# A change to a kernel

A Trainium2 kernel in raw Bass. Each change is traced through the code before it is run; then its result is given, and at the end why.

## The inputs

From the reference program:

~~~python
kernel_name = 'mk_metaformer_d2_conv_nchw128_r4_d44d09'
~~~

The reference program's inputs, by name, type and shape:

~~~text
x: float32 [8, 32, 24, 24]
L0_conv_W_trans: float32 [96, 32]
L0_ffn_gate_w: float32 [16, 32]
L0_ffn_gate_b: float32 [16]
L0_ffn_weight1: float32 [16, 33, 128]
L0_ffn_weight2: float32 [16, 129, 32]
L1_conv_Wconv: float32 [32, 32]
L1_conv_bconv: float32 [32]
L1_conv_Wa: float32 [81, 81]
L1_conv_ba: float32 [81]
L1_conv_Wb: float32 [81, 81]
L1_conv_bb: float32 [81]
L1_conv_Wc: float32 [81, 81]
L1_conv_bc: float32 [81]
L1_ffn_ffn_w1: float32 [33, 19, 32, 128]
L1_ffn_ffn_b1: float32 [33, 19, 128]
L1_ffn_ffn_w2: float32 [33, 19, 128, 32]
L1_ffn_ffn_b2: float32 [33, 19, 32]
L1_ffn_wq: float32 [33, 19, 32, 32]
L1_ffn_wk: float32 [33, 19, 32, 32]
L1_ffn_wv: float32 [33, 19, 32, 32]
L1_ffn_wo: float32 [33, 19, 32, 32]
L1_ffn_attn_mask: bool [33, 19]
L1_ffn_ffn_mask: bool [33, 19]
~~~

## The kernel

This version passes the check below. Parts that the changes do not touch are left out, as marked.

~~~python
from contextlib import ExitStack
import concourse.bass as bass
import numpy as np
from concourse import mybir
B, C, HH, WW = 8, 32, 24, 24
S = HH * WW
P = 128
TB = P // C
T = B // TB
HS = S // 2
HEADS, HD, NBR = 4, C // 4, 9
PW = WW + 2
QS = S // 4
TRI = 3
E_, H1, K_ = 16, 128, 8
SC_, NCH = 96, S // 96
FULL, TAIL = S // P, S % P
R, NP = 9, 3
R2, NPT = R * R, NP * NP
RV = HH // NP
V2 = RV * RV
BAND = NP * V2
GRP = P // NPT
NGRP = -(-B * C // GRP)
GW = GRP * NPT
ALL = NGRP - 1
END = B * C - ALL * GRP
GW_END = END * NPT
NB_, NOPS = 33, 19
# ... lines 30 to 71 left out
def metaformer(nc, x, L0_conv_W_trans, L0_ffn_gate_w, L0_ffn_gate_b, L0_ffn_weight1, L0_ffn_weight2,
# ... lines 73 to 78 left out
    with ctx:
        def sb(name, shape, dt=f32):
            return ctx.enter_context(nc.sbuf_tensor(name, shape, dt))
        def sem(name):
            return ctx.enter_context(nc.semaphore(name))
        cst = sb("cst", [P, NCST])
        def con(name, rows=P, first=0):
            return cst[first:first + rows, OFF[name][0]:OFF[name][1]]
        idn = con("idn")
        prods = sb("prods", [P, T, NBR + 1, S])
        x_in = prods[:, :, NBR, :]
        xs = [None] + [sb(f"x{i}", [P, T, S]) for i in (1, 2, 3)]
        sq = sb("sq", [P, T, S])
        xc = sb("xc", [P, T, S])
        std = sb("std", [P, QS])
        rstd = sb("rstd", [P, QS])
# ... lines 95 to 105 left out
        attn = sb("attn", [P, NBR, QS])
        smax2 = sb("smax2", [P, 2, QS])
        smax = sb("smax", [P, QS])
        srec = sb("srec", [P, QS])
# ... lines 110 to 116 stand in the diff
        ntop = sb("ntop", [P, 1])
        psum_ = sb("psum_", [P, 1])
        prec = sb("prec", [P, 1])
        yT = sb("yT", [P, FULL + 1, T, P])
        pickT = sb("pickT", [P, FULL + 1, P])
        pool_bd = sb("pool_bd", [P, TB, TB * B])
        ew1 = sb("ew1", [P, TB, H1])
        eb1 = sb("eb1", [E_, H1])
        ew2 = sb("ew2", [P, E_, 2, C])
        eb2 = sb("eb2", [E_, 2, C])
        ew2_sum = sb("ew2_sum", [P, E_])
        eb2_sum = sb("eb2_sum", [E_, 1])
        hid_x = sb("hid_x", [H1, E_, 32])
        eout_bd = sb("eout_bd", [P, 2, B, C])
# ... lines 131 to 142 left out
        x3b = sb("x3b", [P, T, S])
        fw1 = sb("fw1", [P, H1])
        fw2 = sb("fw2", [H1, C])
        fb1 = sb("fb1", [H1, 1])
        fb2 = sb("fb2", [P, 1])
        fb2_row = sb("fb2_row", [1, C])
        one = sb("one", [1, 1])
        tok_h = sb("tok_h", [H1, 1])
        token = sb("token", [1, C])
        relu_h = prods[:, 0, 0:B, :]
# ... lines 153 to 158 left out
        both = sb("both", [1, NB_ * NOPS])
# ... lines 160 to 185 left out
        PS = ctx.enter_context(nc.psum_tensor("PS", [P, 8, 512], f32))
        x_ld = [sem(f"x_ld{i}") for i in range(3)]
        c0_in, c1_in, c2_in, gb_ld, w_ld, wconv_ld, ew_ld, mask_ld, out_st = (
            sem(n) for n in ("c0_in", "c1_in", "c2_in", "gb_ld", "w_ld", "wconv_ld", "ew_ld", "mask_ld", "out_st"))
        border0, sq_set, eps_set, bd_zero, xT_ones, code_st = (
            sem(n) for n in ("border0", "sq_set", "eps_set", "bd_zero", "xT_ones", "code_st"))
        wT_done, wT_copied, mab_done, mab_copied = (
            sem(n) for n in ("wT_done", "wT_copied", "mab_done", "mab_copied"))
        xc_rdy, xc_copied, sq_rdy, var_rdy, std_rdy, rstd_rdy, rwide_rdy, y_rdy = (
            sem(n) for n in ("xc_rdy", "xc_copied", "sq_rdy", "var_rdy", "std_rdy", "rstd_rdy", "rwide_rdy", "y_rdy"))
        qkv_done, qkv_rdy, prod_rdy, gprod_rdy, score_rdy, smax_rdy, sdiff_rdy, sexp_rdy, ssum_rdy = (
            sem(n) for n in ("qkv_done", "qkv_rdy", "prod_rdy", "gprod_rdy", "score_rdy", "smax_rdy", "sdiff_rdy", "sexp_rdy",
                             "ssum_rdy"))
        srec_rdy, norm_dve, norm_pool, spread_rdy, tap_rdy, padd_rdy, vadd_rdy = (
# ... lines 200 to 208 stand in the diff
        eo_done, eobd_rdy, scat_done, ewc_sum, ewc_rdy, scat_copied = (
            sem(n) for n in ("eo_done", "eobd_rdy", "scat_done", "ewc_sum", "ewc_rdy", "scat_copied"))
        pT_done, xT_rdy, u_done, u_rdy, gram_done, gram_rdy, cval_rdy, yv_done, yv_rdy, back_done = (
            sem(n) for n in ("pT_done", "xT_rdy", "u_done", "u_rdy", "gram_done", "gram_rdy", "cval_rdy", "yv_done",
                             "yv_rdy", "back_done"))
        late_rdy, next_rdy, h_upd, row_done, ctl_step, ctrl_rdy, fw_ld, aw_ld = (
# ... lines 215 to 222 stand in the diff
        def half(t, first=0, step=2):
            return PS[:, first + step * t:first + step * t + 2, 0:HS]
        def quarters(a, t):
            return a[:, t, 0:S].rearrange("p (q s) -> p q s", q=4)
        def wide(t, first):
# ... lines 228 to 234 stand in the diff
            return a.rearrange("p (r i c j) -> p i j r c", r=RV, i=NP, c=RV)[:, i, :, :, :]
        def band(first, i):
            return PS[:, first + i // 2, (i % 2) * BAND:(i % 2 + 1) * BAND].rearrange("p (j r c) -> p j r c", j=NP, r=RV)
# ... lines 238 to 245 left out
        QKV = [(0, 0, 0), (1, 0, 2), (0, 1, 4), (1, 1, 6), (2, 0, 0), (2, 1, 4)]
# ... lines 247 to 252 left out
        GROUPS = T * NBR // TRI
        def ring(p):
            return RING[p % len(RING)]
        def taps(a, t, q, dy):
# ... lines 257 to 272 stand in the diff
        FW_DMAS = 16 * 2
        ADVE_R = 1 + B * ADVE_B
        def pool_src(j, e):
            a = PS[j * C:(j + 1) * C, 3, 0:T * E_ * TB].rearrange("c (t g e b) -> c e b g t", t=T, b=TB, e=TB)
# ... lines 277 to 283 left out
        def hid_cells():
            a = hid_x[:, 0, 0:B]
            return bass.AP(a.tensor, a.offset, [a.ap[0], [TB * 32, TB], [32 + B, TB], [1, B]])
        def flat2(a):
            return a.rearrange("p (g s) -> p g s", g=2)
        x_sem = (None, x1_rdy, x2_rdy, x3_rdy)
        y_sem = (y_rdy, y_rdy, y_rdy, h_upd)
        def pair(i):
            return min(2, NPT - 2 * i)
# ... lines 293 to 300 left out
        def wait_for(eng, signal, value):
            eng.wait_ge(signal, value)
            if not isinstance(value, int):
                eng.sem_inc(waited, 1)
# ... lines 305 to 314 left out
        def _(sp):
# ... lines 316 to 326 left out
            for i, (w, b) in enumerate(((L1_conv_Wa, L1_conv_ba), (L1_conv_Wb, L1_conv_bb), (L1_conv_Wc, L1_conv_bc))):
                dst = (wa, wb, wc)[i]
# ... lines 329 to 372 left out
        def _(pool):
# ... lines 374 to 460 left out
            nc.gpsimd.tensor_tensor(bits, bits, anyf[:, :], ALU.mult).then_inc(code_st, 1)
            pool.wait_ge(code_st, 7)
            nc.gpsimd.tensor_scalar(bits, bits, float(NONE), None, ALU.add).then_inc(code_st, 1)
            x2_sum()
            for t in range(T):
                pool.wait_ge(h_upd, t + 1)
# ... lines 467 to 469 left out
        def _(pe):
            def keep_clock(n, bank):
                for i in range(n):
                    nc.tensor.matmul(PS[:, bank, 0:HS], sq[:, 0, 0:P], sq[:, 0, 0:HS], start=True, stop=True)
# ... lines 474 to 478 left out
            def variances(i):
                mean = con("mean").rearrange("p (t m) -> p t m", t=T)
                for t in range(T):
                    for q in range(4):
                        if q % 2 == 0:
                            pe.wait_ge(sq_rdy, 2 * (T * i + t) + q // 2 + 1)
                        last = nc.tensor.matmul(PS[32 * q:32 * q + 32, VB[i], 0:QS], mean[:, t, :], sq[:, t, q * QS:(q + 1) * QS],
                                                start=(t == 0), stop=(t == T - 1), skip_group_check=True)
                last.then_inc(var_rdy, 1)
                if i != 2:
                    keep_clock(2, VB[i] + 1)
            def widen(i):
                pe.wait_ge(rstd_rdy, i + 1)
                for t in range(T):
                    for q in range(4):
# ... lines 494 to 499 stand in the diff
                variances(i)
                widen(i)
            pe.wait_ge(sq_set, 1)
            keep_clock(3, 7)
# ... lines 504 to 507 left out
            pe.wait_ge(xc_copied, 1)
            nc.tensor.transpose(PS[0:C, 0, WT:WT + 96], w_nat[:, :], idn[0:96, 0:96])
            nc.tensor.transpose(PS[0:C, 0, WG:WG + E_], gw_nat[:, :], idn[0:E_, 0:E_])
            nc.tensor.transpose(PS[0:C, 0, WG + E_:WG + E_ + C], wc_nat[:, :], idn[0:C, 0:C]).then_inc(wT_done, 1)
# ... lines 512 to 514 left out
            def qkv_product(i):
                w, t, bank = QKV[i]
# ... lines 517 to 519 left out
                if i == 1:
                    pe.wait_ge(xc_copied, T)
# ... lines 522 to 552 left out
            def sums(m):
                pe.wait_ge(sexp_rdy, m + 1)
                for n in range(m * TRI, (m + 1) * TRI):
                    last = nc.tensor.matmul(PS[:, SUM_BANK, 0:QS], idn, att[:, n, :], start=(n == 0), stop=(n == NBR - 1),
                                            skip_group_check=True)
                if m == NBR // TRI - 1:
                    last.then_inc(ssum_rdy, 1)
# ... lines 560 to 567 left out
            def spreads(g):
                t, m = divmod(g, NBR // TRI)
                pe.wait_ge(*((norm_dve, 1) if m == 0 else (norm_pool, m)))
                for h in range(2):
                    if g >= 2 or g + h == 2:
                        pe.wait_ge(tap_rdy, 4 * g - 2)
                    for q in (2 * h, 2 * h + 1):
                        last = nc.tensor.matmul(PS[:, ring(2 * g + h)[q % 2], 0:TRI * QS], band_of(t, q),
                                                attn[32 * q:32 * q + 32, m * TRI:(m + 1) * TRI, :], start=True, stop=True)
# ... lines 577 to 587 stand in the diff
            add_tap(2)
            spreads(2)
            pe.wait_ge(padd_rdy, 1)
# ... lines 591 to 606 left out
            pe.wait_ge(padd_rdy, 8)
            add_tap(15)
            pe.wait_ge(vadd_rdy, 1)
# ... lines 610 to 615 stand in the diff
                for g in range(2):
                    last = nc.tensor.matmul(PS[:, g, 0:HS], gate_bd[:, t, :], cut(y, t)[:, g, :],
                                            start=(t == 0), stop=(t == T - 1), skip_group_check=True)
            last.then_inc(logit_done, 1)
            for c in range(FULL + 1):
                w = P if c < FULL else TAIL
                for t in range(T):
                    last = nc.tensor.transpose(PS[0:w, 4 + c // 2, ((c % 2) * T + t) * P:((c % 2) * T + t + 1) * P],
# ... lines 624 to 634 stand in the diff
            pe.wait_ge(yT_rdy, 3)
            for t in range(T):
                for c in range(FULL + 1):
                    w = P if c < FULL else TAIL
                    pe.wait_ge(pickT_rdy, 1 + c // FULL)
                    last = nc.tensor.matmul(PS[:, 3, 64 * t:64 * t + 64], yT[0:w, c, t, :],
# ... lines 641 to 650 stand in the diff
                                            patches(pick, i), start=(kind == 0), stop=True, skip_group_check=True)
                    if kind == 1 and i > 0:
                        last.then_inc(xc_rdy, 1)
# ... lines 654 to 676 stand in the diff
            pe.wait_ge(eobd_rdy, 1)
            scatter(0, 1)
            scatter(1, 1)
            variances(2)
            pe.wait_ge(eobd_rdy, 2)
            pe.wait_ge(xc_copied, 2 * T + 1)
            scatter(0, 0)
            widen(2)
            pe.wait_ge(xc_copied, 2 * T + 2)
            scatter(1, 0)
            def pixels_out(i):
                if i < T:
                    pe.wait_ge(scat_copied, i + 1)
# ... lines 690 to 702 stand in the diff
            for i in range(1, PAIRS):
                pixels_out(i)
                mab_product(i - 1)
# ... lines 706 to 737 left out
            yv_quad(0)
            gram_quad(3)
            yv_quad(1)
# ... lines 741 to 746 stand in the diff
                for p in range(NPT):
                    last = nc.tensor.transpose(PS[:, BACK_BANK[t] + p // 6, (p % 6) * V2:(p % 6 + 1) * V2],
                                               yv3[:, p, t * P:(t + 1) * P], idn[0:V2, 0:V2])
                last.then_inc(back_done, 1)
            def first_token(h_, bank):
                nc.tensor.transpose(PS[0:1, bank, 0:C], h_[0:C, 0, 0:1], idn[0:C, 0:C]).then_inc(row_done, 1)
# ... lines 753 to 756 left out
            variances(3)
            pe.wait_ge(ctl_step, 2)
            cr = pe.alloc_register("pe_code")
# ... lines 760 to 793 stand in the diff
            keep_clock(1, 1)
            pe.wait_ge(xc_copied, 4 * T)
            with pe.While(lambda: pe.snap(cr) < NONE):
                c_ = pe.snap(cr, min_val=0, max_val=4 * NB_ * NOPS - 1)
                with pe.If((c_ & 2) > 0):
                    na = pe.snap(runs_a, min_val=0, max_val=NB_)
                    wait_for(pe, aw_ld, na * 64 + 64)
# ... lines 801 to 829 left out
                    pe.reg_add(runs_a, runs_a, 1)
                with pe.If((c_ & 1) > 0):
                    na = pe.snap(runs_a, min_val=0, max_val=NB_)
# ... lines 833 to 847 stand in the diff
                with pe.If((c_ & 1) < 1):
                    na = pe.snap(runs_a, min_val=0, max_val=NB_)
                    nf = pe.snap(runs_f, min_val=0, max_val=NB_)
                    wait_for(pe, h_upd, na * T + nf * T + T)
# ... lines 852 to 857 left out
        def _(act):
            act.dma_start(cst[:, 0:OFF["mean"][0]], consts[:, 0:OFF["mean"][0]]).then_inc(c0_in, 16)
            act.dma_start(x_in[:, 1, :], x[TB:B].rearrange("b c h w -> (b c) (h w)")).then_inc(x_ld[2], 16)
            def layernorm(i, eps):
# ... lines 862 to 866 left out
                def keep(t):
# ... lines 868 to 873 left out
                    last.then_inc(xc_copied, 1)
# ... lines 875 to 887 left out
            def qkv_out(i):
                w, t, bank = QKV[i]
                act.wait_ge(qkv_done, i + 1)
                src = PS[:, bank:bank + 2, 0:HS]
                if w == 0:
                    nc.scalar.copy(cut(q_sb, t), src).then_inc(qkv_rdy, 1)
                else:
                    nc.scalar.copy(inner((kpad, vpad)[w - 1], t), rows24(src)).then_inc(qkv_rdy, 1)
# ... lines 896 to 900 left out
            nc.scalar.copy(wcT[0:V2 + 1, :].rearrange("k (r c) -> k r c", r=RV),
                           PS[0:V2 + 1, 7, P:P + R2].rearrange("k (r c) -> k r c", r=R)[:, 0:RV, 0:RV]).then_inc(mab_copied, 1)
            qkv_out(5)
            for m in range(NBR // TRI):
                act.wait_ge(sdiff_rdy, m + 1)
                nc.scalar.activation(att[:, m * TRI:(m + 1) * TRI, :], att[:, m * TRI:(m + 1) * TRI, :], ACT.Exp,
                                     scale=HD ** -0.5).then_inc(sexp_rdy, 1)
# ... lines 908 to 910 left out
            act.wait_ge(logit_done, 1)
            act.wait_ge(gb_ld, 16)
            nc.scalar.activation(logit[:, :].rearrange("p (g s) -> p g s", g=2), PS[:, 0:2, 0:HS], ACT.Identity,
                                 bias=gb[:, :]).then_inc(logit_rdy, 1)
# ... lines 915 to 920 stand in the diff
                nc.scalar.copy(yT[0:w, c:c + n, :, :].rearrange("k c t p -> k (c t p)"), PS[0:w, 4 + c // 2, 0:n * T * P]).then_inc(yT_rdy, 1)
            load_table(ACT.Gelu)
            act.wait_ge(pool_done, 1)
            act.wait_ge(border0, 1)
            for j in (2, 3):
                for e in range(TB):
# ... lines 927 to 933 stand in the diff
                act.wait_ge(scat_done, t + 1)
                for g in range(2):
                    src, px = piece(2, t, g)
                    last = nc.scalar.copy(xs[2][:, t, px], src)
                last.then_inc(scat_copied, 1)
            act.wait_ge(x1_half, 1)
# ... lines 940 to 946 stand in the diff
                g0, n = QUADS[k]
                act.wait_ge(gram_done, k + 1)
                full = n if g0 + n < NGRP else n - 1
# ... lines 950 to 977 left out
            with act.While(lambda: act.snap(cr) < NONE):
                c_ = act.snap(cr, min_val=0, max_val=4 * NB_ * NOPS - 1)
                with act.If((c_ & 2) > 0):
                    na = act.snap(runs_a, min_val=0, max_val=NB_)
                    with act.Fori(0, B) as b:
                        with act.Fori(0, NCH) as i:
                            wait_for(act, at_dve, na * ADVE_R + 1 + b * ADVE_B + 2 + i * ADVE_I + 3)
                            nc.scalar.activation(prow[:, :].rearrange("p (g s) -> p g s", g=2), PS[0:SC_, 0:2, 0:HS], ACT.Exp,
                                                 scale=C ** -0.5, bias=nmax[:, 1:2], accum_out=rsum[:, :]).then_inc(at_act, 1)
                    act.reg_add(runs_a, runs_a, 1)
                with act.If((c_ & 1) > 0):
# ... lines 989 to 1002 stand in the diff
                        nc.scalar.activation(h[:, t, 2 * BAND:S], PS[:, Z_BANK[t] + 1, 0:BAND], ACT.Identity,
                                             bias=fb2[:, :]).then_inc(h_upd, 1)
# ... lines 1005 to 1009 left out
        def _(dve):
# ... lines 1011 to 1016 left out
            def layernorm(i, dst):
                dve.wait_ge(std_rdy, i + 1)
                nc.vector.reciprocal(rstd[:, :], std[:, :]).then_inc(rstd_rdy, 1)
                if i == 0:
                    for j in range(TB):
                        rows = slice(j * C, (j + 1) * C)
                        nc.vector.tensor_copy(gate_cols(j), PS[0:C, 0, WG:WG + E_].unsqueeze(1).to_broadcast([C, T, E_]))
                        last = nc.vector.tensor_copy(conv_bd[rows, j * C:(j + 1) * C], PS[0:C, 0, WG + E_:WG + E_ + C])
                    last.then_inc(wT_copied, 1)
                dve.wait_ge(rwide_rdy, i + 1)
                for t in range(T):
                    dve.wait_ge(xc_copied, T * i + t + 1)
                    nc.vector.tensor_tensor(quarters(dst, t), wide(t, VB[i]), quarters(xc, t), ALU.mult).then_inc(y_sem[i], 1)
            layernorm(0, y)
            for t in range(T):
                for n in range(NDVE):
                    dy, dx = divmod(n, 3)
                    if n == 0:
                        dve.wait_ge(qkv_rdy, 2 * t + 2)
                    nc.vector.tensor_tensor(prods[:, t, n, :].rearrange("p (g r c) -> p g r c", g=2, c=WW),
                                            rows24(half(t, Q_BANK, 4)),
                                            kpad[:, t, dy:dy + HH, dx:dx + WW].rearrange("p (g r) c -> p g r c", g=2),
                                            ALU.mult).then_inc(prod_rdy, 1)
# ... lines 1040 to 1048 left out
            for m in range(NBR // TRI):
                nc.vector.tensor_tensor(att[:, m * TRI:(m + 1) * TRI, :], PS[:, SCORE[m], 0:TRI * QS].rearrange("p (m s) -> p m s", s=QS),
                                        smax[:, :].unsqueeze(1).to_broadcast(part), ALU.subtract).then_inc(sdiff_rdy, 1)
            dve.wait_ge(ssum_rdy, 1)
            nc.vector.reciprocal(srec[:, :], PS[:, SUM_BANK, 0:QS]).then_inc(srec_rdy, 1)
            dve.wait_ge(srec_rdy, 1)
            nc.vector.tensor_tensor(attn[:, 0:TRI, :], att[:, 0:TRI, :], srec[:, :].unsqueeze(1).to_broadcast(part),
                                    ALU.mult).then_inc(norm_dve, 1)
            dve.wait_ge(qkv_rdy, 6)
            for g in range(GROUPS):
                t, m = divmod(g, NBR // TRI)
                for q in range(4):
                    if q % 2 == 0:
                        dve.wait_ge(spread_rdy, 2 * g + q // 2 + 1)
                    nc.vector.tensor_tensor(
                        prods[:, t, m * TRI:(m + 1) * TRI, q * QS:(q + 1) * QS].rearrange("p n (r c) -> p n r c", c=WW),
                        PS[:, ring(2 * g + q // 2)[q % 2], 0:TRI * QS].rearrange("p (n r c) -> p n r c", n=TRI, c=WW),
                        taps(vpad, t, q, m), ALU.mult).then_inc(tap_rdy, 1)
# ... lines 1067 to 1072 stand in the diff
            dve.wait_ge(ewc_sum, 2)
# ... lines 1074 to 1096 stand in the diff
                for e in range(TB):
                    last = nc.vector.tensor_copy(pool_dst(j, e), pool_src(j, e))
# ... lines 1099 to 1113 stand in the diff
                nc.vector.tensor_tensor(tail(xT[0:V2, :], i).rearrange("k (p j) -> k p j", p=n), cells[:, :, ALL * GRP:],
                                        bc_rows[:, ALL * GRP:].unsqueeze(1).to_broadcast([V2, n, END]), ALU.add).then_inc(xT_rdy, 1)
            for k, (g0, n) in enumerate(QUADS):
# ... lines 1117 to 1138 left out
            def choose(n, token, after=()):
# ... lines 1140 to 1146 left out
                nc.vector.max_index(ridx[:, :], rmax[:, :], token).then_inc(ctl_step, 1)
# ... lines 1148 to 1151 left out
                nc.vector.tensor_scalar(hot[:, :], con("iop", 1), opf[:, :], None, ALU.is_equal).then_inc(ctl_step, 1)
                between(4)
                wait_for(dve, ctl_step, base + 4)
                nc.vector.tensor_tensor(csel[:, :, :], code[:, :, :], hot[:, :].unsqueeze(1).to_broadcast([1, NB_, NOPS]),
                                        ALU.mult).then_inc(ctl_step, 1)
                between(5)
                wait_for(dve, ctl_step, base + 5)
                nc.vector.tensor_reduce(cand[:, :], csel[:, :, :], AX.X, ALU.add).then_inc(ctl_step, 1)
# ... lines 1160 to 1162 left out
            def strike_out(n):
                wait_for(dve, next_rdy, n + 1)
                nc.vector.tensor_scalar(late[:, :], con("istep", 1), nextf[:, :], float(NONE), ALU.is_le, ALU.mult).then_inc(late_rdy, 1)
                wait_for(dve, late_rdy, 2 * n + 1)
                nc.vector.tensor_tensor(code[:, :, :], code[:, :, :], late[:, :].unsqueeze(2).to_broadcast([1, NB_, NOPS]),
                                        ALU.add).then_inc(late_rdy, 1)
                wait_for(dve, late_rdy, 2 * n + 2)
            dve.sem_inc(fw_free, 1)
            dve.wait_ge(row_done, 1)
            choose(0, PS[0:1, 6, 0:NOPS])
            strike_out(0)
# ... lines 1174 to 1187 stand in the diff
                last.then_inc(fin_rdy, 1)
            with dve.While(lambda: dve.snap(cr) < NONE):
                c_ = dve.snap(cr, min_val=0, max_val=4 * NB_ * NOPS - 1)
                with dve.If((c_ & 2) > 0):
                    na = dve.snap(runs_a, min_val=0, max_val=NB_)
                    wait_for(dve, h_upd, na * T + dve.snap(runs_f, min_val=0, max_val=NB_) * T + T)
# ... lines 1194 to 1196 left out
                    with dve.Fori(0, B) as b:
# ... lines 1198 to 1205 left out
                        with dve.Fori(0, NCH) as i:
# ... lines 1207 to 1211 left out
                            nc.vector.tensor_reduce(nmax[:, 0:1], PS[0:SC_, 0:2, 0:HS], AX.XY, ALU.max, negate=True).then_inc(at_dve, 1)
                            wait_for(dve, at_dve, di + 2)
                            nc.vector.tensor_scalar(nmax[:, 1:2], nmax[:, 0:1], C ** -0.5, None, ALU.mult).then_inc(at_dve, 1)
                            wait_for(dve, at_act, (na * B + b) * AACT_B + i + 1)
                            nc.vector.reciprocal(rrec[:, :], rsum[:, :]).then_inc(at_dve, 1)
                            wait_for(dve, at_dve, di + 4)
                            nc.vector.tensor_scalar(arow[:, :], prow[:, :], rrec[:, :], None, ALU.mult).then_inc(at_dve, 1)
                            wait_for(dve, at_pe, pi + 2)
                            nc.vector.tensor_copy(aT[:, :, :].rearrange("k (g c) q -> k g (c q)", g=2), PS[0:SC_, 2:4, 0:HS]).then_inc(at_dve, 1)
# ... lines 1221 to 1223 left out
                        nc.vector.tensor_copy(h0[:, bass.ds(b, 1), :].rearrange("c b (g s) -> c (b g) s", g=2), PS[0:C, 6:8, 0:HS]).then_inc(at_dve, 1)
                    dve.wait_ge(fin_rdy, T)
                    wait_for(dve, at_dve, na * ADVE_R + ADVE_R)
                    for j in range(TB):
                        last = nc.vector.tensor_copy(h[j * C:(j + 1) * C, :, :], h0[:, j::TB, :])
                    last.then_inc(h_upd, T)
                    dve.reg_add(runs_a, runs_a, 1)
# ... lines 1231 to 1243 stand in the diff
                    for t in range(T):
                        result(t, nf)
                    dve.reg_add(runs_f, runs_f, 1)
# ... lines 1247 to 1256 left out
                wait_for(dve, h_upd, T * (dve.snap(runs_a, min_val=0, max_val=NB_) + dve.snap(runs_f, min_val=0, max_val=NB_)) + T)
# ... lines 1258 to 1280 left out
~~~

## The check

Each version is built for the chip and then run in the instruction-level simulator with its race detector on. The run must end, and the outputs must be finite and agree with the reference within bounds. A version can fail by a data race, a semaphore race, a deadlock, NaN or inf, wrong values, a read of memory that it has not written, or a refusal by the build. The simulator fills memory that was never written with NaN and refuses most reads of bytes that still belong to an earlier tile. The race detector takes semaphore waits and drains, with what follows from them, as order. Queue order serves between TensorE's matmuls and transposes, except in the row-tile case below; on another engine it does not order a compute instruction's write after an earlier compute instruction's read, whatever the distance. It also counts as data races, when nothing orders them, two engines on one PSUM bank and 32-partition quadrant, reads included; two matmuls from different row tiles of one tiling mode into one bank and quadrant; and two Pool instructions in which different Q7 cores both read or both write the same 16 partitions, the cores being counted from each operand's start partition. A wait on an engine's compute instruction covers its earlier compute instructions. Most reads of SBUF or PSUM bytes last written under another tensor's name are refused, padding included.

## Change 1, to the kernel above

~~~diff
--- before.py
+++ after.py
@@ -110,7 +110,7 @@
         gb = sb("gb", [P, 1])
         logit = sb("logit", [P, S])
         rest = sb("rest", [P, S])
-        ismine = sb("ismine", [P, S])
+        share = sb("share", [P, P])
         prob = sb("prob", [P, S])
         pick = sb("pick", [P, S])
         top8 = sb("top8", [P, K_])
@@ -200,9 +200,9 @@
             sem(n) for n in ("srec_rdy", "norm_dve", "norm_pool", "spread_rdy", "tap_rdy", "padd_rdy", "vadd_rdy"))
         x1_part, x1_half, x1_rdy, x2_rdy, x3_rdy = (
             sem(n) for n in ("x1_part", "x1_half", "x1_rdy", "x2_rdy", "x3_rdy"))
-        logit_done, logit_rdy, yT_done, yT_rdy, top_rdy, ntop_rdy, rest_rdy, mine_rdy, prob_rdy, prec_rdy = (
+        logit_done, logit_rdy, yT_done, yT_rdy, top_rdy, ntop_rdy, rest_rdy, share_rdy, prob_rdy, prec_rdy = (
             sem(n) for n in ("logit_done", "logit_rdy", "yT_done", "yT_rdy", "top_rdy", "ntop_rdy", "rest_rdy",
-                             "mine_rdy", "prob_rdy", "prec_rdy"))
+                             "share_rdy", "prob_rdy", "prec_rdy"))
         pick_rdy, pickT_done, pickT_rdy, pool_done, pool_dve, pool_act, hid_done, hid_rdy = (
             sem(n) for n in ("pick_rdy", "pickT_done", "pickT_rdy", "pool_done", "pool_dve", "pool_act", "hid_done",
                              "hid_rdy"))
@@ -215,8 +215,8 @@
             sem(n) for n in ("late_rdy", "next_rdy", "h_upd", "row_done", "ctl_step", "ctrl_rdy", "fw_ld", "aw_ld"))
         fw1_ld, fb1_ld, fb2_ld, x3b_rdy, fw_free, z_done, fin_rdy = (
             sem(n) for n in ("fw1_ld", "fb1_ld", "fb2_ld", "x3b_rdy", "fw_free", "z_done", "fin_rdy"))
-        f1_even, f1_odd, relu_even, relu_odd, tok1_done, tok_relu, tok_done, tok_rdy, pool_steps = (
-            sem(n) for n in ("f1_even", "f1_odd", "relu_even", "relu_odd", "tok1_done", "tok_relu", "tok_done", "tok_rdy",
+        f1_done, relu_act, relu_dve, tok1_done, tok_relu, tok_done, tok_rdy, pool_steps = (
+            sem(n) for n in ("f1_done", "relu_act", "relu_dve", "tok1_done", "tok_relu", "tok_done", "tok_rdy",
                              "pool_steps"))
         waited = sem("waited")
         at_pe, at_dve, at_act = (sem(n) for n in ("at_pe", "at_dve", "at_act"))
@@ -228,7 +228,7 @@
             return PS[:, first:first + 4, t * QS:(t + 1) * QS]
         def band_of(t, q):
             return cst[32 * q:32 * q + 32, OFF["heads"][0] + P * t:OFF["heads"][0] + P * (t + 1)]
-        XB, VB = ((0, 2), (2, 0), (4, 6), (0, 2)), (4, 4, 0, 4)
+        XB, VB = ((0, 2), (2, 0), (0, 6), (0, 2)), (4, 4, 2, 4)
         def cut(a, t):
             return a[:, t, 0:S].rearrange("p (g s) -> p g s", g=2)
         def patches(a, i):
@@ -257,16 +257,17 @@
             v = a[:, t, 6 * q + dy:6 * q + dy + 6, 0:WW]
             return bass.AP(v.tensor, v.offset, [v.ap[0], [1, TRI], [PW, 6], [1, WW]])
         QUADS = [(g, min(4, NGRP - g)) for g in range(0, NGRP, 4)]
-        GRAM_BANK = [4, 5, 6, 7, 0]
-        CVAL_BANK = [1, 2, 3, 4, 5]
-        YV_BANK = [1, 2, 3, 6, 7]
+        GRAM_BANK = [0, 1, 2, 3, 4]
+        CVAL_BANK = [5, 6, 7, 0, 1]
+        YV_BANK = [5, 6, 7, 2, 3]
         BACK_BANK = [0, 4]
-        PICK_BANK = (7, 0)
+        PICK_BANK = (7, 2)
         PROB_BANK = 2
-        SLOT = ((0, 2), (4, 6))
-        Z_BANK = (0, 6)
-        TOK = (5, HS)
-        NPAIR = B // 2
+        HID_BANK, EOUT_BANK = 4, 5
+        SLOT = (0, 4)
+        Z_BANK = (0, 4)
+        TOK = (6, 0)
+        NHALF = 2 * T
         PAIRS = -(-NPT // 2)
         APE_I, ADVE_I, AACT_I = 3, 7, 1
         APE_B, ADVE_B, AACT_B = 2 + NCH * APE_I, 3 + NCH * ADVE_I, NCH * AACT_I
@@ -494,6 +495,9 @@
                         last = nc.tensor.matmul(PS[:, VB[i] + q, t * QS:(t + 1) * QS], band_of(t, q), rstd[32 * q:32 * q + 32, :],
                                                 start=True, stop=True, skip_group_check=True)
                 last.then_inc(rwide_rdy, 1)
+                if i < 2:
+                    pe.wait_ge(xc_copied, T * i + 1)
+                    keep_clock(1, XB[i][0] + 1)
             def layernorm(i, src):
                 for t in range(T):
                     centre(i, src, t)
@@ -577,11 +581,10 @@
                     last.then_inc(spread_rdy, 1)
             pe.wait_ge(mab_copied, 1)
             keep_clock(3, SUM_BANK)
-            sums(0)
-            pe.wait_ge(sdiff_rdy, 2)
+            for m in range(NBR // TRI):
+                sums(m)
             add_in(0, x_in[:, 0, :], first=True)
-            sums(1)
-            sums(2)
+            keep_clock(1, ring(0)[0])
             spreads(0)
             spreads(1)
             pe.wait_ge(tap_rdy, 4)
@@ -610,6 +613,10 @@
             add_tap(14, last=True)
             variances(1)
             widen(1)
+            def preload(t):
+                for i in range(NP):
+                    nc.tensor.matmul(band(XB[2][t], i), idn, patches(xc[:, t, :], i), start=(i % 2 == 0), stop=False,
+                                     skip_group_check=True)
             for t in range(T):
                 pe.wait_ge(xc_copied, 2 * T)
                 pe.wait_ge(y_rdy, T + t + 1)
@@ -624,11 +631,15 @@
                                                y[:, t, c * P:c * P + w], idn)
                 if c % 2 or c == FULL:
                     last.then_inc(yT_done, 1)
-            keep_clock(6, 7)
+            pe.wait_ge(logit_rdy, 1)
+            preload(0)
+            keep_clock(3, 7)
             pe.wait_ge(pick_rdy, 1)
+            pe.wait_ge(share_rdy, 1)
             for c in range(FULL + 1):
                 w = P if c < FULL else TAIL
-                last = nc.tensor.transpose(PS[0:w, PICK_BANK[c // FULL], (c % FULL) * P:(c % FULL + 1) * P], pick[:, c * P:c * P + w], idn)
+                last = nc.tensor.matmul(PS[0:w, PICK_BANK[c // FULL], (c % FULL) * P:(c % FULL + 1) * P], pick[:, c * P:c * P + w],
+                                        share[:, :], start=True, stop=True, skip_group_check=True)
                 if c >= FULL - 1:
                     last.then_inc(pickT_done, 1)
             keep_clock(1, 3)
@@ -641,10 +652,6 @@
                                             pickT[0:w, c, :].rearrange("k (e t b) -> k t e b", t=T, b=TB)[:, t, :, :],
                                             start=(c == 0), stop=(c == FULL))
             last.then_inc(pool_done, 1)
-            def preload(t):
-                for i in range(NP):
-                    nc.tensor.matmul(band(XB[2][t], i), idn, patches(xc[:, t, :], i), start=(i % 2 == 0), stop=False,
-                                     skip_group_check=True)
             def scatter(t, kind):
                 for i in range(NP):
                     last = nc.tensor.matmul(band(XB[2][t], i), eout_bd[:, kind, TB * t:TB * (t + 1), :].rearrange("p b c -> p (b c)"),
@@ -654,23 +661,23 @@
                 if kind == 0:
                     last.then_inc(scat_done, 1)
             pe.wait_ge(ew_ld, 16 * 7)
-            nc.tensor.matmul(PS[:, 0, 0:P], eb1[:, :], con("ebias", E_), start=True, stop=False, skip_group_check=True)
-            preload(0)
+            nc.tensor.matmul(PS[:, HID_BANK, 0:P], eb1[:, :], con("ebias", E_), start=True, stop=False, skip_group_check=True)
+            preload(1)
             pe.wait_ge(pool_dve, 1)
             pe.wait_ge(pool_act, 1)
             for g in range(TB):
-                last = nc.tensor.matmul(PS[:, 0, 32 * g:32 * g + 32], ew1[:, g, :], pool_bd[:, g, :],
+                last = nc.tensor.matmul(PS[:, HID_BANK, 32 * g:32 * g + 32], ew1[:, g, :], pool_bd[:, g, :],
                                         start=False, stop=(g == TB - 1), skip_group_check=True)
             last.then_inc(hid_done, 1)
             pe.wait_ge(ewc_rdy, 2)
-            nc.tensor.matmul(PS[:, 1, 0:2 * C], con("ebias", E_), eb2[:, :, :].rearrange("e k c -> e (k c)"), start=True, stop=False,
+            nc.tensor.matmul(PS[:, EOUT_BANK, 0:2 * C], con("ebias", E_), eb2[:, :, :].rearrange("e k c -> e (k c)"), start=True, stop=False,
                              skip_group_check=True)
-            preload(1)
+            keep_clock(1, 3)
             pe.wait_ge(hid_rdy, 1)
             for k in range(TB):
                 for g in range(TB):
                     e = g * TB + k
-                    last = nc.tensor.matmul(PS[32 * g:32 * g + 32, 1, 0:2 * C], hid_x[:, e, :], ew2[:, e, :, :].rearrange("h k c -> h (k c)"),
+                    last = nc.tensor.matmul(PS[32 * g:32 * g + 32, EOUT_BANK, 0:2 * C], hid_x[:, e, :], ew2[:, e, :, :].rearrange("h k c -> h (k c)"),
                                             start=False, stop=(k == TB - 1), skip_group_check=True)
             last.then_inc(eo_done, 1)
             keep_clock(1, 2)
@@ -690,13 +697,13 @@
                 for t in range(T):
                     pe.wait_ge(y_rdy, 2 * T + t + 1)
                     for p in range(2 * i, min(2 * i + 2, NPT)):
-                        last = nc.tensor.matmul(PS[0:V2, (4 + i) % 8, ((p % 2) * T + t) * P:((p % 2) * T + t + 1) * P],
+                        last = nc.tensor.matmul(PS[0:V2, i, ((p % 2) * T + t) * P:((p % 2) * T + t + 1) * P],
                                                 y[:, t, p * V2:(p + 1) * V2], conv_bd[:, :],
                                                 start=True, stop=True, skip_group_check=True)
                 last.then_inc(pT_done, 1)
             def mab_product(i):
                 pe.wait_ge(xT_rdy, i + 1)
-                n, bank = pair(i) * GRP * ALL, (1 + i) % 8
+                n, bank = pair(i) * GRP * ALL, (5 + i) % 8
                 nc.tensor.matmul(PS[:, bank, 0:n], mab[:, :], runs(xT, i), start=True, stop=True)
                 nc.tensor.matmul(PS[:, bank, n:n + pair(i) * END], mab[:, :], tail(xT, i), start=True, stop=True).then_inc(u_done, 1)
             pixels_out(0)
@@ -741,6 +748,7 @@
             gram_quad(4)
             for k in (2, 3, 4):
                 yv_quad(k)
+            keep_clock(1, 1)
             pe.wait_ge(yv_rdy, 5)
             yv3 = yvT[:, :].rearrange("k (p b) -> k p b", p=NPT)
             for t in range(T):
@@ -760,34 +768,30 @@
             pe.wait_ge(ctrl_rdy, 1)
             pe.reg_load(cr, ctrl[0:1, 0:1])
             widen(3)
-            def hidden(p, na, nf):
-                t, j0 = divmod(2 * p, TB)
-                if p == 0:
+            def hidden(k, na, nf):
+                t, g = divmod(k, 2)
+                if k == 0:
                     wait_for(pe, h_upd, na * T + nf * T + 1)
                 else:
                     wait_for(pe, h_upd, na * T + nf * T + T)
-                if p == 1:
+                if k == 1:
                     wait_for(pe, tok_rdy, nf + 1)
-                if p >= 2:
-                    wait_for(pe, relu_even, nf * NPAIR + p - 1)
-                    wait_for(pe, relu_odd, nf * NPAIR + p - 1)
-                for g in range(2):
-                    for j in (j0, j0 + 1):
-                        last = nc.tensor.matmul(PS[:, SLOT[p % 2][j % 2] + g, 0:HS], fw1[j * C:(j + 1) * C, :],
-                                                cut(h, t)[j * C:(j + 1) * C, g, :], start=True, stop=True)
-                        if g == 1:
-                            last.then_inc((f1_even, f1_odd)[j % 2], 1)
+                if k >= 2:
+                    wait_for(pe, relu_act, nf * NHALF + k - 1)
+                    wait_for(pe, relu_dve, nf * NHALF + k - 1)
+                for j in range(TB):
+                    last = nc.tensor.matmul(PS[:, SLOT[k % 2] + j, 0:HS], fw1[j * C:(j + 1) * C, :],
+                                            cut(h, t)[j * C:(j + 1) * C, g, :], start=True, stop=True)
+                last.then_inc(f1_done, 1)
             def second(t, nf):
-                wait_for(pe, relu_even, nf * NPAIR + 2 * t + 2)
-                wait_for(pe, relu_odd, nf * NPAIR + 2 * t + 2)
-                if t == 0:
-                    wait_for(pe, relu_even, nf * NPAIR + 3)
+                wait_for(pe, relu_act, nf * NHALF + 3 + t)
+                wait_for(pe, relu_dve, nf * NHALF + 2 + 2 * t)
                 for i in range(NP):
                     for j in range(TB):
                         last = nc.tensor.matmul(PS[j * C:(j + 1) * C, Z_BANK[t] + i // 2, (i % 2) * BAND:(i % 2 + 1) * BAND], fw2[:, :],
                                                 relu_h[:, t * TB + j, i * BAND:(i + 1) * BAND], start=True, stop=True,
                                                 skip_group_check=True)
-                last.then_inc(z_done, 1)
+                    last.then_inc(z_done, 1)
             runs_a, runs_f, steps = (pe.alloc_register(n) for n in ("pe_a", "pe_f", "pe_s"))
             for r in (runs_a, runs_f, steps):
                 pe.reg_mov(r, 0)
@@ -833,15 +837,15 @@
                     nf = pe.snap(runs_f, min_val=0, max_val=NB_)
                     bank, col = TOK
                     wait_for(pe, fw1_ld, nf * 16 + 16)
+                    wait_for(pe, h_upd, na * T + nf * T + 1)
+                    nc.tensor.matmul(PS[:, bank, col:col + 1], fw1[0:C, :], h[0:C, 0, 0:1], start=True, stop=True).then_inc(tok1_done, 1)
                     hidden(0, na, nf)
-                    wait_for(pe, h_upd, na * T + nf * T + T)
-                    nc.tensor.matmul(PS[:, bank, col:col + 1], fw1[0:C, :], h[0:C, 0, 0:1], start=True, stop=True).then_inc(tok1_done, 1)
                     wait_for(pe, fw_ld, nf * FW_DMAS + FW_DMAS)
                     wait_for(pe, tok_relu, nf + 1)
                     nc.tensor.matmul(PS[0:1, bank, col:col + C], tok_h[:, :], fw2[:, :], start=True, stop=False)
                     nc.tensor.matmul(PS[0:1, bank, col:col + C], one[:, :], fb2_row[:, :], start=False, stop=True).then_inc(tok_done, 1)
-                    for p in range(1, NPAIR):
-                        hidden(p, na, nf)
+                    for k in range(1, NHALF):
+                        hidden(k, na, nf)
                     second(0, nf)
                     second(1, nf)
                     pe.reg_add(runs_f, runs_f, 1)
@@ -915,6 +919,8 @@
             act.wait_ge(ntop_rdy, 1)
             nc.scalar.activation(half(0, PROB_BANK), flat2(logit[:, :]), ACT.Exp, bias=ntop[:, :],
                                  accum_out=psum_[:, :]).then_inc(prob_rdy, 1)
+            act.wait_ge(prec_rdy, 1)
+            nc.scalar.activation(share[:, :], idn, ACT.Copy, scale=prec[:, :]).then_inc(share_rdy, 1)
             for c in range(0, FULL + 1, 2):
                 act.wait_ge(yT_done, c // 2 + 1)
                 n, w = (2, P) if c < FULL else (1, TAIL)
@@ -927,7 +933,7 @@
                     last = nc.scalar.copy(pool_dst(j, e), pool_src(j, e))
             last.then_inc(pool_act, 1)
             act.wait_ge(hid_done, 1)
-            nc.scalar.activation(hid_cells(), PS[:, 0, 0:P].rearrange("p (g e b) -> p g e b", g=TB, e=TB), ACT.Gelu).then_inc(hid_rdy, 1)
+            nc.scalar.activation(hid_cells(), PS[:, HID_BANK, 0:P].rearrange("p (g e b) -> p g e b", g=TB, e=TB), ACT.Gelu).then_inc(hid_rdy, 1)
             load_table(ACT.Sqrt)
             layernorm(2, eps6)
             for t in range(T):
@@ -940,7 +946,7 @@
             act.wait_ge(x1_rdy, 1)
             for i in range(PAIRS):
                 act.wait_ge(u_done, i + 1)
-                n, bank = pair(i) * GRP * ALL, (1 + i) % 8
+                n, bank = pair(i) * GRP * ALL, (5 + i) % 8
                 nc.scalar.copy(runs(uT, i), PS[:, bank, 0:n].rearrange("k (g q) -> k g q", g=ALL))
                 nc.scalar.copy(tail(uT, i), PS[:, bank, n:n + pair(i) * END]).then_inc(u_rdy, 1)
             def cval_quad(k):
@@ -989,14 +995,19 @@
                     nf = act.snap(runs_f, min_val=0, max_val=NB_)
                     load_table(ACT.Relu)
                     wait_for(act, fb1_ld, nf * 16 + 16)
-                    for p in range(NPAIR):
-                        wait_for(act, f1_even, nf * NPAIR + p + 1)
-                        nc.scalar.activation(relu_h[:, 2 * p, :].rearrange("p (g s) -> p g s", g=2),
-                                             half(0, SLOT[p % 2][0]), ACT.Relu, bias=fb1[:, :]).then_inc(relu_even, 1)
-                        if p in (1, 2):
-                            if p == 1:
-                                wait_for(act, fb2_ld, nf * 16 + 16)
-                            nc.scalar.activation(x3b[:, p - 1, :], xs[3][:, p - 1, :], ACT.Identity, bias=fb2[:, :]).then_inc(x3b_rdy, 1)
+                    bank, col = TOK
+                    wait_for(act, tok1_done, nf + 1)
+                    nc.scalar.activation(tok_h[:, :], PS[:, bank, col:col + 1], ACT.Relu, bias=fb1[:, :]).then_inc(tok_relu, 1)
+                    wait_for(act, tok_done, nf + 1)
+                    nc.scalar.copy(token[:, :], PS[0:1, bank, col:col + C]).then_inc(tok_rdy, 1)
+                    for k in range(NHALF):
+                        t, g = divmod(k, 2)
+                        wait_for(act, f1_done, nf * NHALF + k + 1)
+                        nc.scalar.activation(relu_h[:, t * TB:t * TB + 2, g * HS:(g + 1) * HS], half(0, SLOT[k % 2]),
+                                             ACT.Relu, bias=fb1[:, :]).then_inc(relu_act, 1)
+                    wait_for(act, fb2_ld, nf * 16 + 16)
+                    for t in range(T):
+                        nc.scalar.activation(x3b[:, t, :], xs[3][:, t, :], ACT.Identity, bias=fb2[:, :]).then_inc(x3b_rdy, 1)
                     for t in range(T):
                         wait_for(act, fin_rdy, T + T * act.snap(steps, min_val=0, max_val=NB_) + t + 1)
                         nc.scalar.activation(h[:, t, 0:2 * BAND], PS[:, Z_BANK[t], 0:2 * BAND], ACT.Identity, bias=fb2[:, :])
@@ -1067,6 +1078,20 @@
             dve.wait_ge(tap_rdy, 4 * GROUPS)
             nc.vector.tensor_tensor(prods[:, 1, 5, :], prods[:, 1, 5, :], prods[:, 1, 8, :], ALU.add).then_inc(vadd_rdy, 1)
             layernorm(1, y)
+            dve.wait_ge(logit_rdy, 1)
+            nc.vector.max(top8[:, :], logit[:, :]).then_inc(top_rdy, 1)
+            dve.wait_ge(top_rdy, 1)
+            nc.vector.tensor_scalar(ntop[:, :], top8[:, 0:1], -1.0, None, ALU.mult).then_inc(ntop_rdy, 1)
+            nc.vector.match_replace(rest[:, :], top8[:, :], logit[:, :], -3e38).then_inc(rest_rdy, 1)
+            dve.wait_ge(rest_rdy, 1)
+            dve.wait_ge(prob_rdy, 1)
+            nc.vector.reciprocal(prec[:, :], psum_[:, :]).then_inc(prec_rdy, 1)
+            nc.vector.scalar_tensor_tensor(flat2(pick[:, :]), flat2(rest[:, :]), -3e38, half(0, PROB_BANK),
+                                           ALU.is_le, ALU.mult).then_inc(pick_rdy, 1)
+            for i, (n, w) in enumerate(((FULL, P), (1, TAIL))):
+                dve.wait_ge(pickT_done, i + 1)
+                nc.vector.tensor_copy(pickT[0:w, FULL * i:FULL * i + n, :].rearrange("k c p -> k (c p)"),
+                                      PS[0:w, PICK_BANK[i], 0:n * P]).then_inc(pickT_rdy, 1)
             dve.wait_ge(ew_ld, 16 * 7)
             for w, total, rows in ((ew2[:, :, :, :], ew2_sum, P), (eb2[:, :, :].unsqueeze(1), eb2_sum, E_)):
                 nc.vector.tensor_reduce(total[:, :], w[:, :, 0, :], AX.X, ALU.add).then_inc(ewc_sum, 1)
@@ -1074,23 +1099,6 @@
             for w, total, rows in ((ew2[:, :, :, :], ew2_sum, P), (eb2[:, :, :].unsqueeze(1), eb2_sum, E_)):
                 nc.vector.scalar_tensor_tensor(w[:, :, 1, :], total[:, :].unsqueeze(2).to_broadcast([rows, total.shape[1], C]), -1.0 / C,
                                                w[:, :, 0, :], ALU.mult, ALU.add).then_inc(ewc_rdy, 1)
-            dve.wait_ge(logit_rdy, 1)
-            nc.vector.max(top8[:, :], logit[:, :]).then_inc(top_rdy, 1)
-            dve.wait_ge(top_rdy, 1)
-            nc.vector.tensor_scalar(ntop[:, :], top8[:, 0:1], -1.0, None, ALU.mult).then_inc(ntop_rdy, 1)
-            nc.vector.match_replace(rest[:, :], top8[:, :], logit[:, :], -3e38).then_inc(rest_rdy, 1)
-            dve.wait_ge(rest_rdy, 1)
-            nc.vector.tensor_scalar(ismine[:, :], rest[:, :], -3e38, None, ALU.is_le).then_inc(mine_rdy, 1)
-            dve.wait_ge(prob_rdy, 1)
-            nc.vector.reciprocal(prec[:, :], psum_[:, :]).then_inc(prec_rdy, 1)
-            dve.wait_ge(prec_rdy, 1)
-            dve.wait_ge(mine_rdy, 1)
-            nc.vector.scalar_tensor_tensor(flat2(pick[:, :]), half(0, PROB_BANK), prec[:, :], flat2(ismine[:, :]),
-                                           ALU.mult, ALU.mult).then_inc(pick_rdy, 1)
-            for i, (n, w) in enumerate(((FULL, P), (1, TAIL))):
-                dve.wait_ge(pickT_done, i + 1)
-                nc.vector.tensor_copy(pickT[0:w, FULL * i:FULL * i + n, :].rearrange("k c p -> k (c p)"),
-                                      PS[0:w, PICK_BANK[i], 0:n * P]).then_inc(pickT_rdy, 1)
             dve.wait_ge(border0, 1)
             dve.wait_ge(pool_done, 1)
             for j in (0, 1):
@@ -1099,15 +1107,16 @@
             last.then_inc(pool_dve, 1)
             dve.wait_ge(eo_done, 1)
             for kind in (1, 0):
-                nc.vector.tensor_tensor(eout_bd[:, kind, :, :], PS[:, 1, kind * C:(kind + 1) * C].unsqueeze(1).to_broadcast([P, B, C]),
-                                        con("own").unsqueeze(2).to_broadcast([P, B, C]), ALU.mult).then_inc(eobd_rdy, 1)
+                nc.vector.scalar_tensor_tensor(eout_bd[:, kind, :, :],
+                                               PS[:, EOUT_BANK, kind * C:(kind + 1) * C].unsqueeze(1).to_broadcast([P, B, C]), prec[:, :],
+                                               con("own").unsqueeze(2).to_broadcast([P, B, C]), ALU.mult, ALU.mult).then_inc(eobd_rdy, 1)
             layernorm(2, y)
             dve.wait_ge(wconv_ld, 16 * 7)
             dve.wait_ge(xT_ones, 3)
             for i in range(5):
                 dve.wait_ge(pT_done, i + 1)
                 n = pair(i)
-                cells = PS[0:V2, (4 + i) % 8, 0:n * B * C].rearrange("k (p b) -> k p b", p=n)
+                cells = PS[0:V2, i, 0:n * B * C].rearrange("k (p b) -> k p b", p=n)
                 nc.vector.tensor_tensor(by_patch(xT[0:V2, :], i), cells[:, :, 0:ALL * GRP].rearrange("k p (g j) -> k p g j", j=GRP),
                                         bc_rows[:, 0:ALL * GRP].rearrange("k (g j) -> k g j", j=GRP).unsqueeze(1)
                                         .to_broadcast([V2, n, ALL, GRP]), ALU.add)
@@ -1174,14 +1183,15 @@
             layernorm(3, h)
             dve.wait_ge(ctrl_rdy, 1)
             dve.reg_load(cr, ctrl[0:1, 0:1])
-            def relu(p, nf):
-                wait_for(dve, f1_odd, nf * NPAIR + p + 1)
-                nc.vector.tensor_scalar(relu_h[:, 2 * p + 1, :].rearrange("p (g s) -> p g s", g=2), half(0, SLOT[p % 2][1]),
-                                        fb1[:, :], 0.0, ALU.add, ALU.max).then_inc(relu_odd, 1)
+            def relu(k, nf):
+                t, g = divmod(k, 2)
+                wait_for(dve, f1_done, nf * NHALF + k + 1)
+                nc.vector.tensor_scalar(relu_h[:, t * TB + 2:t * TB + 4, g * HS:(g + 1) * HS], half(0, SLOT[k % 2] + 2),
+                                        fb1[:, :], 0.0, ALU.add, ALU.max).then_inc(relu_dve, 1)
             def result(t, nf):
                 wait_for(dve, x3b_rdy, nf * T + t + 1)
-                wait_for(dve, z_done, nf * T + t + 1)
                 for i in range(NP):
+                    wait_for(dve, z_done, (nf * T + t) * NP + i + 1)
                     px = slice(i * BAND, (i + 1) * BAND)
                     last = nc.vector.tensor_tensor(patches(y[:, t, :], i), band(Z_BANK[t], i),
                                                    x3b[:, t, px].rearrange("p (j r c) -> p j r c", j=NP, r=RV), ALU.add)
@@ -1231,13 +1241,8 @@
                 with dve.If((c_ & 1) > 0):
                     nf = dve.snap(runs_f, min_val=0, max_val=NB_)
                     st = dve.snap(steps, min_val=0, max_val=NB_)
-                    bank, col = TOK
                     wait_for(dve, fb1_ld, nf * 16 + 16)
-                    wait_for(dve, tok1_done, nf + 1)
-                    nc.vector.tensor_scalar(tok_h[:, :], PS[:, bank, col:col + 1], fb1[:, :], 0.0, ALU.add, ALU.max).then_inc(tok_relu, 1)
                     relu(0, nf)
-                    wait_for(dve, tok_done, nf + 1)
-                    nc.vector.tensor_copy(token[:, :], PS[0:1, bank, col:col + C]).then_inc(tok_rdy, 1)
                     wait_for(dve, tok_rdy, nf + 1)
                     choose(st + 1, token[:, 0:NOPS], after={2: lambda: relu(1, nf), 4: lambda: relu(2, nf), 5: lambda: relu(3, nf)})
                     dve.wait_ge(fin_rdy, T)
~~~

### Trace

1. The hunks in order.
   - `ismine` becomes `share` [P, P], and `mine_rdy` becomes `share_rdy`.
   - `f1_done`, `relu_act`, `relu_dve` replace the even/odd semaphores.
   - `XB[2]` becomes (0, 6) and `VB[2]` becomes 2. GRAM, CVAL, YV, PICK, HID, EOUT, SLOT, Z and TOK banks move.
   - `widen` gains a `keep_clock`; the sums lose one wait and gain a `keep_clock`.
   - `preload(0)` moves up to follow `logit_rdy`. The pick transpose becomes a matmul by `share`.
   - Expert matmuls move to banks 4 and 5; pixel banks become `i`, u banks `(5 + i) % 8`.
   - `keep_clock(1, 1)` follows the yv quads.
   - `hidden` works on halves with all four j, `second` increments `z_done` inside the i loop, and the first-token matmul moves ahead of `hidden(0)`.
   - ACT builds `share`, does the token relu and copy, and takes half the relus.
   - DVE runs top-8 earlier, drops `ismine`, multiplies `eout_bd` by `prec`, and `result` waits per i.

2. Is `share` complete before use? ACT waits `prec_rdy` 1 and writes all P by P, then increments `share_rdy`; PE waits `share_rdy` 1. The scale is a [P, 1] pointer, which the Trainium skill allows for ACTIVATE. `pick` is unnormalised, so the matmul by identity times `prec` carries the factor per source partition. Output column m is row m of `pick` times `prec[m]`: the pick transpose itself is scaled.

3. Then is the second factor `prec` in `eout_bd` a double count? The pooled sums carry one factor as dispatch weights. The scatter multiplies `eout_bd` by `patches(pick, i)`, which now lacks the factor, and `eout_bd` row (expert row) supplies it. The old `pick` carried it in both places, so the counts match. DVE reads `prec`, its own earlier write, without `prec_rdy`, but `eo_done` follows PE's wait on `share_rdy`, which follows ACT's wait on `prec_rdy`. Ordered.

4. Banks in the middle section. `preload(0)` writes banks 0 and 1 after `logit_rdy`, when ACT has finished `PS[:, 0:2]`. PICK bank 2 holds the exponentials, read by DVE before `pick_rdy`, which PE waits for. `preload(1)` writes 6 and 7: bank 6 held yT chunk 4, covered by `yT_rdy` 3, and bank 7 pickT, covered by `pickT_rdy`. HID bank 4 and EOUT bank 5 are likewise behind `yT_rdy` 3. `keep_clock(1, 3)` follows `pool_dve` and `pool_act`. `widen(2)` writes banks 2 to 5, after `eobd_rdy` 2 for bank 5 and `hid_rdy` for bank 4. These close.

5. Patch stage. u banks run 5, 6, 7, 0, 1 for i = 0..4. At i = 0, bank 5 held wide values, read before `y_rdy` 2T+2. At i = 1, bank 6 held scatter t = 1, copied before `scat_copied` 2, which `pixels_out(1)` waits for. At i = 3, bank 0 held pixels 0, read before `xT_rdy` 1. No conflict in the printed lines; the bodies of the gram and yv quads are left out.

6. `hidden` slots. k = 0 uses banks 0–3, k = 1 banks 4–7, k = 2 banks 0–3 behind both relu counts nf*4+1, k = 3 banks 4–7 behind nf*4+2. ACT reads banks SLOT, SLOT+1 and DVE SLOT+2, SLOT+3. The four row tiles j take four different banks, so no row-tile clash. `hidden(1)` overwrites TOK bank 6 only after `tok_rdy`, which ACT increments after copying. No cycle: ACT's token work comes before its relus, and `hidden(0)` is already issued before the two tok matmuls that stand behind the wait for `tok_relu`.

7. The moved token matmul: `wait_for(pe, h_upd, na * T + nf * T + 1)`, then a write to `PS[:, bank, col:col + 1]` with `TOK = (6, 0)`. Formerly it waited for `+ T` and used bank 5. In the first F run with na = nf = 0, the value is 1. Who increments `h_upd` first? `layernorm(3, h)`: `y_sem[3]` is `h_upd`, one per t, and each trip reads `wide(t, VB[3])` with `VB[3]` = 4, thus `PS[:, 4:8, t*QS:(t+1)*QS]`. T is 2.

8. Does anything else hold the token matmul behind trip t = 1? PE passes `xc_copied` 4*T, which ACT increments and DVE's t = 1 trip merely waits for too; `ctrl_rdy` is waited for before `widen(3)`; `fw1_ld` is a DMA count. None of these printed waits follows DVE's second multiply. At `h_upd` = 1, DVE reads bank 6, columns QS to 2*QS, all partitions, while PE writes bank 6, column 0, all partitions. The columns differ, but the Trainium skill's PSUM page says collisions are per bank and 32-partition quadrant, at disjoint columns too. If the first step is an A step, it waits for more; an F-first step meets the race.

9. A second place: `second`. For t = 0, BAND = 3*64 = 192. i = 0 writes bank 0 columns 0–191, then `z_done` becomes 1; i = 1 writes bank 0 columns 192–383; i = 2 writes bank 1. DVE in `result(0)` waits `z_done` ≥ (nf*T+t)*NP+i+1 = 1 and reads `band(0, 0)`, which is in bank 0. Does something order it after the i = 1 matmuls? `x3b_rdy` comes from ACT after its k = 3 relu and the bias load, with no dependence on `second`. `fin_rdy` T is older. `choose` depends on `tok_rdy` and the relus, all incremented before or beside `second(0)`.

10. So PE's i = 1 write and DVE's i = 0 read share bank 0 and every quadrant unordered, and bank 4 likewise for t = 1 at `z_done` 4 versus 5. By contrast the scatter code increments only for `i > 0`, once bank pair (0, 1) is whole. This exposure exists in every F run, whichever step comes first.

11. `second` against the relu reads: `relu_act` 3 frees banks 0 and 1 for t = 0, and DVE's k = 2 relu reads banks 2 and 3 only. For t = 1 both counts reach 4. This closes, as does h in the next run, since ACT waits for `fin_rdy` before reading Z.

12. Weighing: values and deadlock checks hold in the printed lines. Two unordered same-bank pairs stand, PE write against DVE read: bank 6 at the token matmul, then banks 0 and 4 in the second FFN product. The forecast is a data race reported on PSUM; the remaining doubt is whether the inputs take an F step and whether a left-out line orders the pair.

Verdict before the run: it fails with a data race (chance of passing: 6 in 100).

### Result

The version failed with a data race.

~~~text
PsumBankConflict: PSUM bank conflict (core 0): PE WRITE(PS) and the earlier DVE READ(PS) both use PSUM bank 6, partitions 0-31, and nothing orders them: the earlier instruction is DVE instruction #120 and engine PE is only synchronized with DVE instructions through #119.
Prior Instruction I-1570 : DVE TensorTensor wait:S[xc_copied]>=8 out=[dt.float32@h_set+576:[[1152, 128], [1, 576]]] in=[dt.float32@PS_set+2192:[[4096, 128], [512, 4], [1, 144]], dt.float32@xc_set+576:[[1152, 128], [1, 576]]] op=AluOpType.mult  update:S[h_upd]++1
Current Instruction I-957 :  PE Matmult out=[dt.float32@PS_set+3072:[[4096, 128], [1, 1]]] in=[dt.float32@h_set:[[1152, 32], [1, 1]], dt.float32@fw1_set:[[128, 32], [1, 128]]] start_tensor_calc=True stop_tensor_calc=True tile_size=(32, 128) tile_position=(0, 0)  update:S[tok1_done]++1
~~~

## Trying a fix

Steps 7 and 8 found it: I-1570, DVE instruction #120, is the t = 1 multiply reading bank 6; I-957 is the token matmul, released through #119 by `h_upd` 1. It needs T. Steps 9 and 10 give the sibling, mended too: `z_done` must wait for `i > 0`.

~~~diff
--- before.py
+++ after.py
@@ -792,5 +792,6 @@
                                                 relu_h[:, t * TB + j, i * BAND:(i + 1) * BAND], start=True, stop=True,
                                                 skip_group_check=True)
-                    last.then_inc(z_done, 1)
+                    if i > 0:
+                        last.then_inc(z_done, 1)
             runs_a, runs_f, steps = (pe.alloc_register(n) for n in ("pe_a", "pe_f", "pe_s"))
             for r in (runs_a, runs_f, steps):
@@ -838,5 +839,5 @@
                     bank, col = TOK
                     wait_for(pe, fw1_ld, nf * 16 + 16)
-                    wait_for(pe, h_upd, na * T + nf * T + 1)
+                    wait_for(pe, h_upd, na * T + nf * T + T)
                     nc.tensor.matmul(PS[:, bank, col:col + 1], fw1[0:C, :], h[0:C, 0, 0:1], start=True, stop=True).then_inc(tok1_done, 1)
                     hidden(0, na, nf)
@@ -1192,5 +1193,5 @@
                 wait_for(dve, x3b_rdy, nf * T + t + 1)
                 for i in range(NP):
-                    wait_for(dve, z_done, (nf * T + t) * NP + i + 1)
+                    wait_for(dve, z_done, (nf * T + t) * (NP - 1) + max(i, 1))
                     px = slice(i * BAND, (i + 1) * BAND)
                     last = nc.vector.tensor_tensor(patches(y[:, t, :], i), band(Z_BANK[t], i),
~~~

`h_upd` at T follows both multiplies, so bank 6 is idle when the token matmul writes it. Each `second` now gives two `z_done` counts, one per finished bank, and `result` waits for 1, 1, 2 at t = 0 and 3, 3, 4 at t = 1, with four per run. No wait is added or removed. The risk is a left-out use of `z_done` or a later fault in the F steps; both look unlikely. Chance of passing: 87 in 100.

The patched version passed the check.

The run confirms that the `+ T` count orders the token matmul after both multiplies; it was not run on a chip. The wait cures the reported fault but gives up an overlap: `hidden(0, na, nf)`, queued behind it, no longer starts at `h_upd` 1. Putting the token matmul back behind `hidden(0)`, with the `+ T` wait between the two, would order the pair and leave `hidden(0)` its start at `h_upd` 1; that was not run. The `z_done` hunks close a second pair by the code, but no run tested them alone.

## Why change 1 failed

The deciding rule, in the check's text and on the Trainium skill's PSUM page, is bank and 32-partition quadrant, not columns. Before the change the token matmul stood behind `hidden(0)` and waited for `+ T`, so both multiplies were done. By that page a chip would be harmed when the two overlap: the collision raises an error and readers mostly get wrong data. An overlap on a chip is not run.

The trace in hindsight. The forecast was right. Steps 7 and 8 decided it and name the very pair in the message. Step 10's aside on the scatter is inexact: its first increment, after i = 1, comes when only the first bank of the pair is whole, not both. The failing run settles step 12's doubt for this pair: the inputs do take an F step first, and no left-out line orders it. Step 5 left the gram and yv quads open, as their bodies are not printed. The second fault, of steps 9 and 10, is not in the message and no run showed it, so it stays a reading of the code. The patched version does not have it: `if i > 0:` lets the count rise only once the bank is whole, and the waits follow with `max(i, 1)`.

To carry over. When a PE write is moved ahead under a smaller semaphore count or into another PSUM bank, list every access by another engine to that bank in the quadrants that the write touches, whatever its columns. Check that the count, or another wait on the way, orders the write after each earlier one, and that each later one waits for the write.
